# A change to a kernel

A Trainium2 kernel in raw Bass. Each change is traced through the code before it is run; then its result is given, and at the end why.

## The inputs

The reference program's inputs, by name, type and shape:

~~~text
x: float32 [6250, 256]
src: int32 [100000]
dst: int32 [100000]
edge_weight1: float32 [100000, 1]
L0_gnn_mW1: float32 [513, 256]
L0_gnn_mb1: float32 [256]
L0_gnn_ln_g: float32 [256]
L0_gnn_ln_b: float32 [256]
L0_gnn_mW2: float32 [256, 256]
L0_gnn_mb2: float32 [256]
L0_gnn_uW1: float32 [512, 256]
L0_gnn_ub1: float32 [256]
L0_gnn_uW2: float32 [256, 256]
L0_gnn_ub2: float32 [256]
L0_ffn_router_w: float32 [8, 256]
L0_ffn_w1: float32 [8, 256, 256]
L0_ffn_b1: float32 [8, 256]
L0_ffn_w2: float32 [8, 256, 256]
L0_ffn_b2: float32 [8, 256]
~~~

## The kernel

This version passes the check below. Parts that the changes do not touch are left out, as marked.

~~~python
from contextlib import ExitStack
import numpy as np
import concourse.bass as bass
from concourse import mybir
from concourse.alu_op_type import AluOpType as ALU
f32, bf16, i32 = mybir.dt.float32, mybir.dt.bfloat16, mybir.dt.int32
i16 = mybir.dt.int16
ACT = mybir.ActivationFunctionType
AX = mybir.AxisListType
P = 128
N, D, E, X = 6250, 256, 100000, 8
KC = D // P
NB = 125
BK = N // NB
# ... lines 15 to 17 left out
GC = 50
NG = EC // GC
SB = 10
NS = GC // SB
# ... lines 22 to 28 left out
TB = 4
# ... lines 30 to 43 left out
assert BK * NB == N and EC * NB == E and NG * GC == EC and NS * SB == GC
# ... lines 45 to 47 left out
CB = 2
NC = GC // CB
# ... lines 50 to 77 left out
    last = (n - 1) // unroll
# ... lines 79 to 93 left out
def wait(eng, sem, value):
    if isinstance(value, int) and value <= 0:
        return
    eng.wait_ge(sem, value)
# ... lines 98 to 101 left out
def gnn_moe_kernel(nc, x, src, dst, edge_w, mW1, mb1, ln_g, ln_b, mW2, mb2, uW1, ub1, uW2, ub2,
                   router_w, w1, b1, w2, b2, out):
    ctx = ExitStack()
    with ctx:
        def sb(name, shape, dt=f32):
            return ctx.enter_context(nc.sbuf_tensor(name, shape, dt))
        def sem(name):
            return ctx.enter_context(nc.semaphore(name))
# ... lines 110 to 134 left out
        ps = ctx.enter_context(nc.psum_tensor("ps", [P, 8, 512], f32))
        at = [0]
        def cut(floats, shape=None, dt=f32, restart=False, **dims):
# ... lines 138 to 155 left out
        nch, lc, before, delta, step_of, lcp, fresh = [chunks() for _ in range(7)]
        sel = [chunks() for _ in range(2)]
        ring_end = RI * SB * (P + 2 * LO)
# ... lines 159 to 164 left out
        hi1 = cut(RI * SB * P, "p (r c n) -> p r c n", r=RI, c=SB)
        lov = cut(RI * SB * 2 * LO, "p (r c f n) -> p r c f n", r=RI, c=SB, n=LO)
        assert at[0] == ring_end
        lo1 = cut(2 * SB * LO // 2, "p (r c n) -> p r c n", dt=bf16, r=2, c=SB)
        prod = cut(2 * GC // NS * BK, "p (r c b) -> p r c b", r=2, c=SB)
        val = cut(EC * 2, "p (c f) -> p c f", f=2)
        onesf = cut(P)
        onesh = cut(P // 2, dt=bf16)
        trib = cut(P // 2, dt=bf16)
        pick = cut(NC, dt=bf16)[:, 0:2 * NC - 1]
        ahead = cut(NC + 1, dt=bf16)[:, 0:NC]
# ... lines 176 to 201 left out
        tt = cut(NG * BK // 2, "p (g b) -> p g b", dt=bf16, g=NG)
# ... lines 203 to 205 left out
        def one_hot(g):
            flat = ohb[:, g * GC * BK:(g + 1) * GC * BK] if g < NG - 1 else ohl[:, 0:GC * BK]
            return flat.rearrange("p (c b) -> p c b", c=GC)
        prods = prod.rearrange("p r c b -> p (r c b)")
# ... lines 210 to 222 left out
        W2g = ring[:, 8 * TF + KC * D:8 * TF + 2 * KC * D].rearrange("p (k n) -> p k n", k=KC)
        assert 8 * TF + 2 * KC * D <= ring_end
        passed_pool = sem("passed_pool")
        passed_dve = sem("passed_dve")
        passed_act = sem("passed_act")
        src_in = sem("src_in")
        edges_in = sem("edges_in")
        x_in = sem("x_in")
        w_in = sem("w_in")
        w2_in = sem("w2_in")
        consts = sem("consts")
        zeros_set = sem("zeros_set")
        zeros_out = sem("zeros_out")
        pads_set = sem("pads_set")
        rk = sem("vector_chain")
        tri_ready = sem("tri_ready")
        oh_ready = sem("block_one_hots")
        cnt_ps = sem("counts_summed")
        tt_ps = sem("column_counts")
        tt_ready = sem("column_counts_copied")
        lc_ready = sem("chunk_starts")
        blk_ready = sem("blk_ready")
        blk_out = sem("blk_out")
        blk_in = sem("blk_in")
# ... lines 247 to 252 stand in the diff
        sorted_ps = sem("columns_sorted")
        staged = sem("chunks_staged")
        stat_mean = sem("row_means")
        stat_sq = sem("row_spreads")
        scat = [sem(f"scattered{i}") for i in range(RG)]
        scat_done = sem("scat_done")
        recl_in = sem("records_in")
        rows_ready = sem("rows_ready")
        rows_out = sem("rows_out")
        cols_ready = sem("columns_ready")
        cols_tr = sem("columns_turned")
        rel_copied = sem("rel_copied")
        dst_copied = sem("dst_copied")
        var_ready = sem("var_ready")
        std_ready = sem("std_ready")
        wcol_ready = sem("wcol_ready")
        wcol_out = sem("wcol_out")
        wcol_in = sem("wcol_in")
        w2g_ready = sem("w2g_ready")
        w2m_ready = sem("w2m_ready")
        bias_set = sem("bias_set")
        bias_ready = sem("bias_parts")
        hn_coef = sem("hn_coefficients")
        hn_ready = sem("hn_ready")
        hn_tr = sem("hn_tr")
        hnT_ready = sem("hnT_ready")
        ab_ready = sem("ab_ready")
# ... lines 280 to 285 left out
        u_ps = sem("u_ps")
        u_copied = sem("u_copied")
        u_stored = [sem("u_stored0"), sem("u_stored1")]
        LATE = BK - NG * NS // 2
        MID = BK - 2
        uouts = [uout, prods[:, 0:KC * 2 * NB].rearrange("p (k u n) -> p k u n", k=KC, u=2)]
        def late(t):
            return t >= BK - LATE
# ... lines 294 to 303 left out
        with nc.Block() as block:
            @block.sync
            def _(sp):
# ... lines 307 to 345 left out
                for t in range(BK - LATE):
                    stores(t)
                sp.wait_ge(sorted_ps, EC // SB)
                sp.dma_start(W2raw.rearrange("p (k n) -> p k n", k=KC),
                             mW2.rearrange("(k p) n -> p k n", p=P)).then_inc(w2_in, 16)
                for t in range(BK - LATE, MID):
# ... lines 352 to 372 left out
            def _(pool):
# ... lines 374 to 378 left out
                nc.gpsimd.memset(onesh, 1.0).then_inc(consts, 1)
                nc.gpsimd.memset(pick, 0.0).then_inc(consts, 1)
                nc.gpsimd.memset(ahead, 0.0).then_inc(consts, 1)
                nc.gpsimd.memset(tt[0:65], 0.0).then_inc(consts, 1)
# ... lines 383 to 400 left out
                    pool.wait_ge(bias_set, made[0])
                pool.wait_ge(w_in, 16 * 8)
                o, h = slice(0, 1), slice(0, 65)
                after(nc.gpsimd.tensor_copy(wcp[o, 0], w1c[o]))
                after(nc.gpsimd.tensor_tensor(w1c[o], w1c[o], wcp[o, 0], ALU.subtract))
                after(nc.gpsimd.tensor_copy(wcp[o, 1], w1c[o]))
                after(nc.gpsimd.tensor_tensor(w1c[o], w1c[o], wcp[o, 1], ALU.subtract))
                nc.gpsimd.tensor_copy(wcp[o, 2], w1c[o]).then_inc(wcol_ready, 1)
                after(nc.gpsimd.memset(mbp[h], 0.0))
                for k in range(3):
                    row = slice(32 * k, 32 * k + 1)
                    after(nc.gpsimd.tensor_copy(part[h], mb1b[h]))
                    nc.gpsimd.tensor_copy(mbp[row], part[row]).then_inc(bias_ready, 1)
                    pool.wait_ge(bias_ready, k + 1)
                    if k < 2:
                        after(nc.gpsimd.tensor_tensor(mb1b[h], mb1b[h], part[h], ALU.subtract))
                pool.wait_ge(home_ready, 1)
                pool.wait_ge(zeros_out, 64)
                for g in range(NG):
                    i = g % RG
                    pool.wait_ge(staged, g + 1)
                    for k in range(KQ):
                        m = (g + 1) * NS + k // 3
                        if m < NG * NS and k % 3 == 0:
# ... lines 425 to 430 stand in the diff
                for i in range(RG):
                    pool.wait_ge(scat[i], 16 * KQ * (NG // RG))
                for p in TPARTS:
                    nc.gpsimd.dma_start(recl[p], recd[0:CH, :].rearrange("(t r) f -> t (r f)", t=TP)[p]).then_inc(recl_in, 16)
                pool.sem_inc(scat_done, 1)
                nc.gpsimd.memset(tabrow[:, 0:PADT], 0).then_inc(pads_set, 1)
                nc.gpsimd.memset(tabdve[:, 0:PADD], 0).then_inc(pads_set, 1)
            @block.vector
            def _(dve):
                done = [0]
                def link(ins):
                    done[0] += 1
                    ins.then_inc(rk, 1)
                    dve.wait_ge(rk, done[0])
                v = nc.vector
                def block_one_hots(g):
                    cols = blkf[e, g * GC:(g + 1) * GC]
                    v.tensor_tensor(one_hot(g)[e], cols.unsqueeze(2).to_broadcast([NB, GC, BK]),
                                    iota_f[e, 0:BK].unsqueeze(1).to_broadcast([NB, GC, BK]),
                                    ALU.is_equal).then_inc(oh_ready, 1)
                dve.wait_ge(src_in, 16)
                link(v.tensor_copy(srcf[e], srci[e]))
                link(v.tensor_scalar(blkf[e], srcf[e], -float(NB // 2), 1.0 / NB, ALU.add, ALU.mult))
                link(v.tensor_scalar(blkf[e], blkf[e], RND, None, ALU.add))
# ... lines 455 to 460 left out
                v.tensor_copy(ahead[0:NC, :], tri[0:NC, 0:NC]).then_inc(tri_ready, 1)
                v.tensor_copy(trib, tri).then_inc(tri_ready, 1)
                for p in (32, 64):
                    v.memset(ahead[p:p + 1, :], float(CQ)).then_inc(tri_ready, 1)
                dve.wait_ge(edges_in, 32)
                link(v.scalar_tensor_tensor(out=relf[e], in0=blkf[e], scalar=-float(NB), in1=srcf[e],
                                            op0=ALU.mult, op1=ALU.add))
                link(v.tensor_scalar(relf[e], relf[e], 1.0, float(1 << 13), ALU.add, ALU.mult))
# ... lines 469 to 480 left out
                link(v.tensor_tensor_scan(lc.rearrange("p g b -> p (g b)"), fresh.rearrange("p g b -> p (g b)"),
                                          nch.rearrange("p g b -> p (g b)"), 0.0, ALU.mult, ALU.add))
# ... lines 483 to 487 left out
                v.tensor_copy(tt[32:33], step_of[32:33, :, 0:BK]).then_inc(lc_ready, 1)
                v.tensor_tensor(tt[64:65], lc[64:65, :, 0:BK], step_of[64:65, :, 0:BK], ALU.subtract).then_inc(lc_ready, 1)
# ... lines 490 to 493 left out
                link(v.tensor_tensor(tot, before[:, NG - 1, 0:BK], nch[:, NG - 1, 0:BK], ALU.add))
                link(v.tensor_scalar(ntilei, tot, float(CT - 1), None, ALU.add))
                link(v.tensor_scalar(ntilei, ntilei, 5, None, ALU.arith_shift_right))
                link(v.tensor_copy(ntile, ntilei))
                link(v.tensor_tensor_scan(start, onesf[:, 0:BK], ntile, 0.0, ALU.mult, ALU.add))
                link(v.tensor_tensor(start, start, ntile, ALU.subtract))
                ge = cmp.rearrange("p (k b) -> p k b", k=TABP)
                link(v.tensor_tensor(ge, start.unsqueeze(1).to_broadcast([P, TABP, BK]),
                                     gidx.unsqueeze(2).to_broadcast([P, TABP, BK]), ALU.is_le))
                link(v.tensor_reduce(out=tblk, in_=ge, axis=AX.X, op=ALU.add))
                v.tensor_scalar(tblki[:, 0], tblk, -1.0, float(3 * D), ALU.add, ALU.mult).then_inc(blk_ready, 1)
                v.tensor_scalar(tblki[:, 1], tblk, -1.0, float(D), ALU.add, ALU.mult).then_inc(blk_ready, 1)
                link(v.tensor_tensor(delta, before, lc, ALU.subtract))
                link(v.tensor_scalar(start, start, float(CT), None, ALU.mult))
                link(v.tensor_tensor(delta[:, :, 0:BK], delta[:, :, 0:BK], start.unsqueeze(1).to_broadcast([P, NG, BK]), ALU.add))
                link(v.tensor_copy(delta[:, :, BK], spare))
                link(v.tensor_copy(step_of[:, :, 0], delta[:, :, 0]))
                link(v.tensor_tensor(step_of[:, :, 1:BX], delta[:, :, 1:BX], delta[:, :, 0:BK], ALU.subtract))
                link(v.tensor_scalar(lcp, lc, pidn[:, 0:1], None, ALU.subtract))
                for k in range(KQ):
                    link(v.scalar_tensor_tensor(out=sel[k % 2], in0=lcp, scalar=float(P * k), in1=step_of,
                                                op0=ALU.is_le, op1=ALU.mult))
                    link(v.tensor_reduce(out=dsum[:, :, k], in_=sel[k % 2], axis=AX.X, op=ALU.add))
                link(v.tensor_tensor(home, dsum, jj, ALU.add))
                dve.sem_inc(home_ready, 1)
# ... lines 519 to 534 stand in the diff
                    link(v.tensor_scalar(ti[e], qi[e], 9, 2, ALU.arith_shift_right, ALU.logical_shift_left))
                    link(v.tensor_scalar(loi[e], qi[e], CQ - 1, None, ALU.bitwise_and))
                def split_b():
                    link(v.tensor_copy(hif[e], hii[e]))
                    link(v.tensor_tensor(lof[e], loi[e], ti[e], ALU.add))
                def operands(g, s):
                    m = g * NS + s
                    r = m % RI
                    wait(dve, sorted_ps, m - RI + 1)
                    wait(dve, lov_ready, m - 1)
                    wait(dve, w_ready, m - 1)
                    cols = slice(s * SB, (s + 1) * SB)
                    v.tensor_tensor(lo1[e, m % 2], lof[e, cols].unsqueeze(2).to_broadcast([NB, SB, LO]),
                                    iota_f[e, 0:LO].unsqueeze(1).to_broadcast([NB, SB, LO]), ALU.is_equal).then_inc(lo_ready, 1)
                    v.tensor_tensor(hi1[e, r], hif[e, cols].unsqueeze(2).to_broadcast([NB, SB, P]),
                                    iota_f[e, :].unsqueeze(1).to_broadcast([NB, SB, P]), ALU.is_equal).then_inc(rk, 1)
                    done[0] += 1
                    dve.wait_ge(lo_ready, m + 1)
                    v.tensor_tensor(lov[e, r, :, 0, :], lo1[e, m % 2],
                                    val[e, g * GC + s * SB:g * GC + (s + 1) * SB, 0:1].to_broadcast([NB, SB, LO]),
                                    ALU.mult).then_inc(lov_ready, 1)
                def second(t):
                    dve.wait_ge(b_copied, 2 * (t + 1))
                    wait(dve, c3_ready, t)
                    v.tensor_tensor(atmp[e], ps[e, ab_bank(t), 0:D], ablk[e, t, 0], ALU.subtract).then_inc(a_taken, 1)
                def third(t):
                    dve.wait_ge(c2_ready, t + 1)
                    v.tensor_tensor(ablk[e, t, 2], atmp[e], ablk[e, t, 1], ALU.subtract).then_inc(c3_ready, 1)
                def node_parts(m):
                    if m % 2 == 1 and m >= 3:
                        second((m - 3) // 2)
                    if m % 2 == 0 and m >= 4:
                        third((m - 4) // 2)
                dve.wait_ge(bias_ready, 3)
                dve.wait_ge(stat_sq, BK)
# ... lines 570 to 596 stand in the diff
                dve.wait_ge(w2_in, 16)
                for k in range(KC):
                    v.tensor_scalar(W2g[:, k], W2raw[:, k * D:(k + 1) * D], lng[:, k:k + 1], None,
                                    ALU.mult).then_inc(w2g_ready, 1)
                    v.tensor_scalar(lnbb[:, k], onesf, lnb[:, k:k + 1], None, ALU.mult).then_inc(w2g_ready, 1)
                dve.wait_ge(w2m_ready, 1)
                for k in range(KC):
                    v.scalar_tensor_tensor(out=W2c[:, k], in0=ps[:, 0, 0:D], scalar=-1.0 / D, in1=W2g[:, k],
                                           op0=ALU.mult, op1=ALU.add)
                link(v.tensor_tensor(b2c[:, :], b2c[:, :], ps[:, 1, 0:D], ALU.add))
                for t in range(BK - 5, MID):
                    third(t - 1)
                    second(t)
                dve.wait_ge(recl_in, 32)
                pairs = recl.rearrange("p (n f) -> p n f", f=2)
                link(v.tensor_copy(packi, pairs[:, :, 0]))
                link(v.tensor_scalar(relt.bitcast(i32), packi, 13, None, ALU.arith_shift_right))
                link(v.tensor_scalar(packi, packi, (1 << 13) - 1, None, ALU.bitwise_and))
                link(v.tensor_copy(dstt, packi))
                link(v.tensor_scalar(relt, relt.bitcast(i32), -1.0, None, ALU.add))
                dve.sem_inc(cols_ready, 1)
                v.tensor_copy(rowf[:, 0], relt).then_inc(rows_ready, 1)
                link(v.tensor_copy(rowf[:, 1], pairs[:, :, 1]))
                dve.sem_inc(rows_ready, 1)
                link(v.tensor_tensor(wres, pairs[:, :, 1], rowf[:, 1], ALU.subtract))
# ... lines 622 to 634 left out
            def _(act):
                for h in range(2):
                    act.wait_ge(tt_ps, NG // 2 * (h + 1))
                    nc.scalar.activation(tt[0:NC, NG // 2 * h:NG // 2 * (h + 1), :],
# ... lines 639 to 651 left out
                def turned(t):
                    act.wait_ge(hn_tr, t + 1)
                    nc.scalar.activation(agg[:, t, 0:KC * NB], ps[:, u_bank(t), 0:KC * NB], ACT.Copy).then_inc(hnT_ready, 1)
                def update_half(t):
                    act.wait_ge(u_ps, t + 1)
# ... lines 657 to 660 left out
                def halves(t):
                    act.wait_ge(ab_ready, t + 1)
                    act.wait_ge(rank_taken, NS * (min((3 * D * (t + 1) - 1) // (GC * BK), NG - 2) + 1))
# ... lines 664 to 668 left out
                def weights(m):
                    wait(act, sorted_ps, m - RI + 1)
                    act.wait_ge(lo_ready, m + 1)
                    for c in range(SB):
                        last = nc.scalar.activation(lov[e, m % RI, c, 1, :], lo1[e, m % 2, c, :], ACT.Copy,
                                                    scale=val[e, m * SB + c, 1:2])
# ... lines 675 to 691 left out
                for m in range(NG * NS):
                    if m + 1 < NG * NS:
                        weights(m + 1)
                    if m % NS == NS - 1:
                        g = m // NS
# ... lines 697 to 702 left out
                        turned(t)
                        if t > 0:
                            second(t - 1)
                    else:
                        normal(t + 1)
                        update_half(t)
                        halves(t)
                normal(BK - LATE + 1)
                turned(BK - LATE)
                for t in range(BK - LATE, BK):
                    if t == MID:
                        act.wait_ge(cols_tr, 1)
                        for h in range(2):
                            nc.scalar.activation(rec[:, :, 0].rearrange("p (t k) -> p k t", k=TR)[:, 4 * h:4 * h + 4, :],
                                                 ps[:, h, 0:4 * TP].rearrange("p (k t) -> p k t", k=4),
                                                 ACT.Copy).then_inc(rel_copied, 1)
                    if t + 1 < BK:
                        turned(t + 1)
                    second(t - 1)
                    if t + 2 < BK:
                        normal(t + 2)
                    update_half(t)
                    halves(t)
                second(BK - 1)
# ... lines 727 to 749 stand in the diff
                    h, at_g = g // (NG // 2), g % (NG // 2) * BK
                    for c in range(GC):
                        w = NC - 1 - c // CB
                        last = t_.matmul(ps[0:NC, 6 + h, at_g:at_g + BK], pick[e, w:w + NC], one_hot(g)[e, c, :],
                                         start=(c == 0), stop=(c == GC - 1))
                    last.then_inc(tt_ps, 1)
                for h in range(2):
                    pe.wait_ge(tt_ready, h + 1)
                    t_.matmul(ps[:, h, 0:NG // 2 * BK], onesh[0:NC, :],
                              tt[0:NC, NG // 2 * h:NG // 2 * (h + 1), :].rearrange("p g b -> p (g b)"),
                              start=True, stop=True).then_inc(cnt_ps, 1)
                def turn(t):
                    pe.wait_ge(hn_ready, t + 1)
                    if not late(t - 1):
                        wait(pe, u_copied, t)
                    elif late(t - 2):
                        pe.wait_ge(u_copied, t - 1)
                    else:
                        pe.wait_ge(staged, NG)
                    for k in range(KC):
                        last = t_.transpose(ps[:, u_bank(t), k * NB:(k + 1) * NB], agg[e, t, k * P:(k + 1) * P], ident[e, e])
                    last.then_inc(hn_tr, 1)
                def products(t):
                    hT = agg[:, t, 0:KC * NB].rearrange("p (k n) -> p k n", k=KC)
                    pe.wait_ge(hnT_ready, t + 1)
                    for f in range(KC):
                        for k in range(KC):
                            last = t_.matmul(ps[:, u_bank(t), D + f * NB:D + (f + 1) * NB], uW1h[:, k, f * P:(f + 1) * P], hT[:, k, :],
                                             start=(k == 0), stop=(k == KC - 1))
                    last.then_inc(u_ps, 1)
                    last = t - late(t - 1)
                    wait(pe, a_taken, last)
                    wait(pe, b_copied, 2 * last)
                    for k in range(KC):
                        t_.matmul(ps[e, ab_bank(t), :], hT[:, k, :], W1ab[:, k, :], start=(k == 0), stop=False)
# ... lines 785 to 797 stand in the diff
                        pe.wait_ge(lov_ready, m + 1)
                        pe.wait_ge(w_ready, m + 1)
                        r = m % RI
                        for c in range(SB):
                            last = t_.matmul(ps[:, 5, 0:2 * LO], hi1[e, r, c, :],
                                             lov[e, r, c].rearrange("p f n -> p (f n)"),
                                             start=(s + c == 0), stop=(s * SB + c == GC - 1))
                        last.then_inc(sorted_ps, 1)
                        if m % 2 == 0:
# ... lines 807 to 812 stand in the diff
                    products(t)
                pe.wait_ge(w2g_ready, 2 * KC)
                for k in range(KC):
                    nc.tensor.matmul(ps[:, 0, 0:D], onesf, W2g[:, k], start=(k == 0), stop=(k == KC - 1))
                for k in range(KC):
                    last = nc.tensor.matmul(ps[:, 1, 0:D], lnbb[:, k], W2raw[:, k * D:(k + 1) * D],
                                            start=(k == 0), stop=(k == KC - 1))
                last.then_inc(w2m_ready, 1)
                for t in range(BK - 5, MID):
                    turn(t + 1)
                    products(t)
                pe.wait_ge(cols_ready, 1)
                for q, cols in enumerate((relt, dstt)):
                    for k in range(TR):
                        last = t_.transpose(ps[:, 2 * q + k // 4, k % 4 * TP:(k % 4 + 1) * TP], cols[:, k * P:(k + 1) * P],
                                            ident[0:TP, 0:TP])
                    last.then_inc(cols_tr, 1)
                for t in range(MID, BK):
                    if t + 1 < BK:
                        turn(t + 1)
                    products(t)
                pe.wait_ge(dst_copied, 2)
        RE, RB, RS, RT, RO, RQ = 4, 8, 8, 4, 2, 8
        LP, LS, LX, LC, LM, LZ, LG = 1, 2, 4, 5, 8, 9, 10
        NB8 = 4
# ... lines 838 to 854 left out
        def messages():
            n_pairs, n_tails = PAIRS, TAILS
            own = []
            def sem(name):
                own.append(nc.alloc_semaphore(name=name))
                return own[-1]
# ... lines 861 to 875 left out
            with nc.Block() as block:
                @block.sync
                def _(sp):
                    def step(m):
                        r = m.mod(RO)
                        wait(sp, pe_steps, m.of(TB, TB - RO * TB))
                        cols = bass.ds(m.of(2 * TB * P), 2 * TB * P)
                        sp.dma_start(ohT[0:NB, r], srcd[0, cols].partition_broadcast(NB)).then_inc(rows_in[r], 16)
                        sp.dma_start(ohT[NB:P, r], wtd[:, cols]).then_inc(rows_in[r], 16)
                    pipeline(sp, n_tails, 0, RO, step, peel=2)
                @block.gpsimd
                def _(pool):
                    def gather(m):
# ... lines 889 to 892 left out
                        for u in range(2):
                            c = (r * 2 + u)
                            pool.indirect_dma_start(bg[:, r, u, :], None, dstd,
                                                    bass.IndirectOffsetOnAxis(ap=stage_i[:, c:c + 1], axis=0)).then_inc(gath[r], 16)
# ... lines 897 to 901 left out
                def _(dve):
# ... lines 903 to 915 left out
                    def norm(b, k, last):
# ... lines 917 to 924 left out
                        if k == 0:
                            ins = v.scalar_tensor_tensor(out=tmp, in0=ssum[:, now], scalar=1.0 / D ** 2, in1=ssum[:, now],
                                                         op0=ALU.mult, op1=ALU.mult)
                        elif k == 1:
                            ins = v.scalar_tensor_tensor(out=var, in0=ssq[:, now], scalar=1.0 / D, in1=tmp,
                                                         op0=ALU.mult, op1=ALU.subtract)
                        elif k == 2:
                            ins = v.tensor_scalar(var, var, 0.0, EPS, ALU.max, ALU.add)
                        elif k == 3:
                            ins = v.tensor_scalar(seed, var.bitcast(i32), 1, None, ALU.arith_shift_right)
                        elif k == 4:
                            ins = v.tensor_scalar(y.bitcast(i32), seed, -1.0, MAGIC, ALU.mult, ALU.add)
                        elif k == 5:
                            ins = v.tensor_scalar(hvar, var, -0.5, None, ALU.mult)
                        elif t == 0:
                            ins = v.tensor_tensor(tmp, y, y, ALU.mult)
                        elif t == 1:
                            ins = v.tensor_tensor(tmp, tmp, hvar, ALU.mult)
                        else:
                            ins = v.scalar_tensor_tensor(out=y, in0=tmp, scalar=1.5, in1=y, op0=ALU.add, op1=ALU.mult)
# ... lines 945 to 959 left out
                    def step(m):
# ... lines 961 to 979 left out
                        if z.within(n_pairs):
# ... lines 981 to 983 left out
                            for u in range(2):
                                last = v.scalar_tensor_tensor(out=zb[:, u], in0=ps[:, 5 + s, u * D:(u + 1) * D],
                                                              scalar=rstd[:, z.mod(RQ), u:u + 1], in1=b2c[:, :],
                                                              op0=ALU.mult, op1=ALU.add)
# ... lines 988 to 994 left out
                        if z.within(n_pairs):
                            v.tensor_tensor(eh[:, z.mod(RE)], iota_n[:, :].unsqueeze(1).to_broadcast([P, 2, NB]),
                                            rec[:, bass.ds(z.of(2), 2), 0:1].to_broadcast([P, 2, NB]),
# ... lines 998 to 1033 left out
                def _(pe):
                    t_ = nc.tensor
                    regs = [t_.alloc_register(f"block_of_tile{j}") for j in range(16)]
                    offs = [None] * 16
                    ablkf = ablk[:, :, :, :].rearrange("p b k n -> p (b k n)")
                    def enter(it):
                        if isinstance(it, int) and 8 * it >= n_pairs:
                            return
                        t_.load(regs, tabrow[0:1, bass.ds(it * 16 + PADT, 16)])
                        offs[:] = [t_.snap(r, min_val=0, max_val=(BK - 1) * 3 * D) for r in regs]
                    def step(m):
                        if m.within(n_pairs):
# ... lines 1046 to 1049 left out
                            for u in range(2):
                                o = offs[2 * m.mod(8) + u]
                                c = (2 * m.mod(TB) + u) * P
                                for k in range(3):
                                    last = t_.matmul(ps[:, 1 + s, u * D:(u + 1) * D], ohT[:, m.mod(8) // TB, c:c + P],
                                                     ablkf[:, bass.ds(o + k * D, D)], start=(k == 0), stop=(k == 2))
                        a = m - LM
                        if a.within(n_pairs):
# ... lines 1058 to 1060 left out
                            for u in range(2):
                                for k in range(KC):
                                    last = t_.matmul(ps[:, 5 + s, u * D:(u + 1) * D], sT[:, a.mod(RT), u, k], W2c[:, k],
                                                     start=(k == 0), stop=(k == KC - 1))
                        a = m - LX
                        if a.within(n_pairs):
# ... lines 1067 to 1069 left out
                            for u in range(2):
                                for k in range(KC):
                                    c = (u * KC + k) * P
                                    last = t_.transpose(ps[:, 3 + s, c:c + P], sa[:, a.mod(RS), u, k * P:(k + 1) * P], ident[:, :])
                        a = m - LG
                        if a.within(n_pairs):
# ... lines 1076 to 1078 left out
                            for u in range(2):
                                last = t_.matmul(ps[0:NB, (7, 0)[a.mod(2)], u * D:(u + 1) * D], eh[:, a.mod(RE), u], msg[:, a.mod(2), u],
# ... lines 1081 to 1117 left out
        cut(0, restart=True)
# ... lines 1119 to 1167 left out
        with nc.Block() as block:
# ... lines 1169 to 1217 left out
            def _(dve):
                v = nc.vector
                v.tensor_scalar(xscale[n_], mv1[n_, :, 1], 1.0, None, ALU.add).then_inc(xcoef, 1)
                v.scalar_tensor_tensor(out=xshift[n_], in0=mv1[n_, :, 0], scalar=-1.0, in1=mv1[n_, :, 1],
                                       op0=ALU.mult, op1=ALU.mult).then_inc(xcoef, 1)
                dve.wait_ge(xcoef, 2)
                def step(m):
                    s = m.mod(RP)
                    a = m - UT
                    if a.within(NP2):
                        dve.wait_ge(rstd3_ready, a.of(1, 1))
                        both = bass.ds(a.of(2), 2)
                        v.scalar_tensor_tensor(out=mv3[n_, both, 0], in0=pair3[a.mod(2)][n_, :, 0], scalar=-1.0,
                                               in1=mv3[n_, both, 1], op0=ALU.mult, op1=ALU.mult).then_inc(mv3_ready, 1)
# ... lines 1232 to 1260 left out
                    if m.within(NP2):
                        dve.wait_ge(xp_in[s], m.per(RP, 32, 32))
                        for u in range(2):
                            t = bass.ds(m.of(2, u), 1)
                            last = v.scalar_tensor_tensor(out=xh[m.mod(RH)][n_, u], in0=xp[s][n_, u], scalar=xscale[n_, t],
                                                          in1=ub2b[n_, :], op0=ALU.mult, op1=ALU.add)
# ... lines 1267 to 1312 left out
            def _(pe):
                t_ = nc.tensor
                pe.wait_ge(uw_in, 64)
                for k in range(KC):
                    last = t_.transpose(ps[:, 7, k * X:(k + 1) * X], rwr[0:X, k * P:(k + 1) * P], ident[0:X, 0:X])
                last.then_inc(rw_tr, 1)
                pe.wait_ge(rwT_ready, 1)
                def transposes(bank, rows, done):
                    for u in range(2):
                        for k in range(KC):
                            c = k * 2 * NB + u * NB
                            last = t_.transpose(ps[:, bank, c:c + NB], rows[n_, u, k * P:(k + 1) * P], ident[n_, n_])
                    last.then_inc(done, 1)
                def step(m):
# ... lines 1327 to 1332 left out
                    if a.within(NP2):
                        pe.wait_ge(y1_ready, a.of(1, 1))
                        wait(pe, x1_ready, a.of(1, 0))
                        for u in range(2):
                            for k in range(KC):
                                last = t_.matmul(ps[n_, 4, u * D:(u + 1) * D], y1T[a.mod(RP)][:, k, u * NB:(u + 1) * NB], uW2s[:, k],
# ... lines 1339 to 1341 left out
                    if a.within(NP2):
                        pe.wait_ge(aggT_ready, a.of(1, 1))
                        wait(pe, y1b_ready, a.of(1, 0))
                        for f in range(KC):
                            for k in range(KC):
                                last = t_.matmul(ps[:, 2, f * 2 * NB:(f + 1) * 2 * NB], uW1s[:, k, f * P:(f + 1) * P],
# ... lines 1348 to 1350 left out
                    if a.within(NP2):
                        pe.wait_ge(tT_ready, a.of(1, 1))
                        wait(pe, lg_ready, a.of(1, 0))
                        for u in range(2):
                            for k in range(KC):
                                last = t_.matmul(ps[n_, 5, u * X:(u + 1) * X], tT[a.mod(2)][:, k, u * NB:(u + 1) * NB], rws[:, k],
# ... lines 1357 to 1364 left out
        cut(0, restart=True)
# ... lines 1366 to 1391 left out
        with nc.Block() as block:
# ... lines 1393 to 1413 left out
            def _(dve):
                v = nc.vector
                done = [0]
                def link(ins):
                    done[0] += 1
                    ins.then_inc(tk, 1)
                    dve.wait_ge(tk, done[0])
                def wide(a):
                    return a[n_].unsqueeze(2).to_broadcast([NB, BK, X])
                iow = iox[n_].unsqueeze(1).to_broadcast([NB, BK, X])
                dve.wait_ge(iox_ready, 6)
                link(v.tensor_reduce(out=m1[n_], in_=lg[n_], axis=AX.X, op=ALU.max))
                v.tensor_tensor(lg[n_], lg[n_], wide(m1), ALU.subtract).then_inc(sh_ready, 1)
                dve.wait_ge(ex_ready, 1)
                link(v.tensor_reduce(out=rsum[n_], in_=pr[n_], axis=AX.X, op=ALU.add))
                link(v.reciprocal(rsum[n_], rsum[n_]))
                link(v.tensor_tensor(pr[n_], pr[n_], wide(rsum), ALU.mult))
                for top, oh in ((m1, oh1), (m2, oh2)):
                    link(v.tensor_reduce(out=top[n_], in_=pr[n_], axis=AX.X, op=ALU.max))
                    link(v.tensor_tensor(cand[n_], pr[n_], wide(top), ALU.is_lt))
                    link(v.scalar_tensor_tensor(out=cand[n_], in0=cand[n_], scalar=float(X), in1=iow,
                                                op0=ALU.mult, op1=ALU.add))
                    link(v.tensor_reduce(out=isel[n_], in_=cand[n_], axis=AX.X, op=ALU.min))
                    link(v.tensor_tensor(oh[n_], iow, wide(isel), ALU.is_equal))
                    if oh is oh1:
                        link(v.scalar_tensor_tensor(out=pr[n_], in0=oh[n_], scalar=-2.0, in1=pr[n_],
                                                    op0=ALU.mult, op1=ALU.add))
# ... lines 1441 to 1443 left out
                link(v.tensor_tensor(m1[n_], m1[n_], rsum[n_], ALU.mult))
                link(v.tensor_tensor(m2[n_], m2[n_], rsum[n_], ALU.mult))
                for k, oh in ((0, oh1), (1, oh2)):
                    link(v.tensor_copy(taken[n_, :, k, :], oh[n_].rearrange("p t e -> p e t")))
                v.tensor_reduce(out=xcnt[n_], in_=taken[n_].rearrange("p e k t -> p e (k t)"), axis=AX.X,
                                op=ALU.add).then_inc(xcnt_ready, 1)
                takf, slotf = (a.rearrange("p e k t -> p (e k t)") for a in (taken[n_], slot[n_]))
                link(v.tensor_tensor_scan(slotf, onex[n_], takf, 0.0, ALU.mult, ALU.add))
# ... lines 1452 to 1455 left out
                link(v.tensor_tensor_scan(xstart, onex[:, 0:X], xtiles, 0.0, ALU.mult, ALU.add))
                link(v.tensor_tensor(xstart, xstart, xtiles, ALU.subtract))
                link(v.tensor_scalar(xcmp, xstart, pidx, None, ALU.is_le))
                link(v.tensor_reduce(out=xtab, in_=xcmp, axis=AX.X, op=ALU.add))
                v.tensor_scalar(xtabi, xtab, -1.0, float(D), ALU.add, ALU.mult).then_inc(xtab_ready, 1)
                link(v.tensor_scalar(xbase[n_], xstart[n_], float(P), -1.0, ALU.mult, ALU.add))
# ... lines 1462 to 1464 left out
                link(v.tensor_tensor(slot[n_].rearrange("p e k t -> p e (k t)"), slot[n_].rearrange("p e k t -> p e (k t)"),
                                     xbase[n_].unsqueeze(2).to_broadcast([NB, X, K2 * BK]), ALU.add))
                link(v.tensor_tensor(slotf, slotf, takf, ALU.mult))
                link(v.tensor_reduce(out=xposf[n_].rearrange("p k t -> p (k t)"),
                                     in_=slot[n_].rearrange("p e k t -> p (k t) e"), axis=AX.X, op=ALU.add))
# ... lines 1470 to 1475 left out
            def _(pe):
                t_ = nc.tensor
                pe.wait_ge(xcnt_ready, 1)
                t_.matmul(ps[:, 4, 0:X], tri2[n_, :], xcnt[n_], start=True, stop=True).then_inc(xpre_ready, 1)
                t_.matmul(ps[:, 5, 0:X], ones2[n_], xcnt[n_], start=True, stop=True).then_inc(xpre_ready, 1)
# ... lines 1481 to 1483 left out
        cut(0, restart=True)
# ... lines 1485 to 1512 left out
        with nc.Block() as block:
# ... lines 1514 to 1523 left out
            def _(pool):
# ... lines 1525 to 1528 left out
                def route(m):
                    r = m.mod(RS)
                    wait_apart(pool, ts_ready, m.of(1, 1), passed_pool)
                    for k in range(K2):
                        pool.indirect_dma_start(xsd, bass.IndirectOffsetOnAxis(ap=tslot[:, r, k:k + 1], axis=0),
                                                ts[:, r, k], None).then_inc(ts_out[r], 16)
                pipeline(pool, BK, 0, RS, route)
                def step(m):
                    y = m - L2
                    if y.within(XP):
                        r = y.mod(RY)
                        wait_apart(pool, yb_ready, y.of(1, 1), passed_pool)
                        for u in range(2):
                            pool.indirect_dma_start(yd, bass.IndirectOffsetOnAxis(ap=xsr[:, y.mod(RX), u, D:XW], axis=0),
# ... lines 1543 to 1547 left out
            def _(dve):
                v = nc.vector
                def route(m):
# ... lines 1551 to 1554 left out
                    v.tensor_scalar(ts[n_, r, :, 0:D], agg[n_, t, :].to_broadcast([NB, K2, D]),
                                    mv3[n_, t, 1], mv3[n_, t, 0], ALU.mult, ALU.add).then_inc(ts_parts, 1)
# ... lines 1557 to 1610 left out
            def _(pe):
                t_ = nc.tensor
                regs = [t_.alloc_register(f"expert_of_tile{j}") for j in range(2 * (RX + L2))]
                offs = [None] * (2 * (RX + L2))
                def enter(it):
                    for j in range(2 * L2):
                        t_.reg_mov(regs[j], 0 if isinstance(it, int) and it == 0 else regs[2 * RX + j])
                    t_.load(regs[2 * L2:], tabrow[0:1, bass.ds(it * (2 * RX) + PADT, 2 * RX)])
                    offs[:] = [t_.snap(r, min_val=0, max_val=(X - 1) * D) for r in regs]
                def step(m):
                    b = m.c % RX if isinstance(m.it, int) else m.c - RX
                    if m.within(XP):
# ... lines 1623 to 1625 left out
                        for u in range(2):
                            for k in range(KC):
                                c = (u * KC + k) * P
                                last = t_.transpose(ps[:, 0, c:c + P], xs[:, r, u, k * P:(k + 1) * P], ident[:, :])
                        last.then_inc(xs_tr, 1)
                    a = m - L1
                    if a.within(XP):
                        pe.wait_ge(xsT_ready, a.of(1, 1))
                        wait(pe, hb_ready, a.of(1, 0))
                        for u in range(2):
                            o = offs[2 * (b + L2 - L1) + u]
                            for k in range(KC):
                                c = (u * KC + k) * P
                                last = t_.matmul(ps[:, 1, u * D:(u + 1) * D], xsT[:, a.mod(2), c:c + P], w1f[:, k, bass.ds(o, D)],
# ... lines 1640 to 1642 left out
                    if a.within(XP):
                        pe.wait_ge(hT_ready, a.of(1, 1))
                        wait(pe, yb_ready, a.of(1, 0))
                        for u in range(2):
                            o = offs[2 * b + u]
                            for k in range(KC):
                                c = (u * KC + k) * P
                                last = t_.matmul(ps[:, 3, u * D:(u + 1) * D], hT[:, a.mod(2), c:c + P], w2f[:, k, bass.ds(o, D)],
# ... lines 1651 to 1653 left out
                    if a.within(XP):
                        pe.wait_ge(hg_ready, a.of(1, 1))
                        wait(pe, hT_ready, a.of(1, 0))
                        for u in range(2):
                            for k in range(KC):
                                c = (u * KC + k) * P
                                last = t_.transpose(ps[:, 2, c:c + P], hg[:, a.mod(2), u, k * P:(k + 1) * P], ident[:, :])
# ... lines 1661 to 1663 left out
        cut(0, restart=True)
# ... lines 1665 to 1669 left out
        with nc.Block() as block:
# ... lines 1671 to 1692 left out
            def _(dve):
                v = nc.vector
                def step(m):
# ... lines 1696 to 1698 left out
                    for k in range(K2):
                        for u in range(2):
# ... lines 1701 to 1704 left out
                            v.scalar_tensor_tensor(out=acc[n_, r, u], in0=yin[n_, r, u, k], scalar=(m1, m2)[k][n_, t],
                                                   in1=before, op0=ALU.mult, op1=ALU.add).then_inc(acc_add, 1)
# ... lines 1707 to 1723 left out
~~~

## The check

Each version is built for the chip and then run in the instruction-level simulator with its race detector on. The run must end, and the outputs must be finite and agree with the reference within bounds. A version can fail by a data race, a semaphore race, a deadlock, NaN or inf, wrong values, a read of memory that it has not written, or a refusal by the build. The simulator fills memory that was never written with NaN and refuses most reads of bytes that still belong to an earlier tile.

## Change 1, to the kernel above

~~~diff
--- before.py
+++ after.py
@@ -247,6 +247,7 @@
         home_ready = sem("chunk_homes")
         rank_ps = sem("positions_summed")
         rank_taken = sem("positions_taken")
+        pos_ready = sem("positions_added_up")
         lo_ready = sem("low_one_hots")
         lov_ready = sem("sort_operands")
         w_ready = sem("sort_weights")
@@ -425,6 +426,9 @@
                             pool.wait_ge(sorted_ps, m + 1)
                         elif m < NG * NS and k % 3 == 1:
                             pool.wait_ge(ab_ready if m % 2 else hn_tr, m // 2 + 1)
+                        elif g == NG - 1 and k > 0:
+                            t = BK - LATE + (k - 1) // 3
+                            pool.wait_ge((u_ps, ab_ready, hn_tr)[(k - 1) % 3], (t + 1, t + 1, t + 3)[(k - 1) % 3])
                         nc.gpsimd.indirect_dma_start(
                             recd, bass.IndirectOffsetOnAxis(ap=home[:, g, k:k + 1], axis=0),
                             stage[:, i, k * CF:(k + 1) * CF], None).then_inc(scat[i], 16)
@@ -519,16 +523,18 @@
                 qi, hii, ti, loi = small
                 pos, hif, lof = spot
                 made = [0]
-                def positions(g):
-                    dve.wait_ge(rank_ps, g + 1)
-                    for s in range(NS + 1):
-                        if s < NS:
-                            v.tensor_tensor(prod[e, s % 2], one_hot(g)[e, s * SB:(s + 1) * SB, :],
-                                            ps[e, s, 0:SB * BK].rearrange("p (c b) -> p c b", c=SB),
-                                            ALU.mult).then_inc(rank_taken, 1)
-                        if s > 0:
-                            dve.wait_ge(rank_taken, g * NS + s)
-                            link(v.tensor_reduce(out=pos[e, (s - 1) * SB:s * SB], in_=prod[e, (s - 1) % 2], axis=AX.X, op=ALU.add))
+                def take(g, s):
+                    m = g * NS + s
+                    dve.wait_ge(rank_ps, m + 1)
+                    wait(dve, pos_ready, m - 1)
+                    v.tensor_tensor(prod[e, s % 2], one_hot(g)[e, s * SB:(s + 1) * SB, :],
+                                    ps[e, s, 0:SB * BK].rearrange("p (c b) -> p c b", c=SB),
+                                    ALU.mult).then_inc(rank_taken, 1)
+                def add_up(g, s):
+                    dve.wait_ge(rank_taken, g * NS + s + 1)
+                    v.tensor_reduce(out=pos[e, s * SB:(s + 1) * SB], in_=prod[e, s % 2], axis=AX.X, op=ALU.add).then_inc(pos_ready, 1)
+                def whole(g):
+                    dve.wait_ge(pos_ready, (g + 1) * NS)
                     link(v.tensor_copy(qi[e], pos[e]))
                 def split_a():
                     link(v.tensor_scalar(hii[e], qi[e], 2, P - 1, ALU.arith_shift_right, ALU.bitwise_and))
@@ -570,27 +576,39 @@
                 link(v.tensor_scalar(mv1[e, :, 0], negm[e], -1.0, None, ALU.mult))
                 link(v.tensor_scalar(mv1[e, :, 1], sqs[e], 1.0 / D, None, ALU.mult))
                 v.tensor_scalar(mv1[e, :, 1], mv1[e, :, 1], EPS, None, ALU.add).then_inc(var_ready, 1)
-                positions(0)
+                for s in range(NS):
+                    take(0, s)
+                    if s > 1:
+                        add_up(0, s - 2)
+                add_up(0, NS - 2)
+                add_up(0, NS - 1)
+                whole(0)
                 dve.wait_ge(std_ready, 1)
                 link(v.reciprocal(mv1[e, :, 1], mv1[e, :, 1]))
                 v.tensor_tensor(sqs[e], negm[e], mv1[e, :, 1], ALU.mult).then_inc(hn_coef, 1)
                 split_a()
                 split_b()
                 for g in range(NG):
-                    for s in range(NS - 2):
+                    more = g + 1 < NG
+                    for s in range(NS):
                         operands(g, s)
+                        if more and s < NS - 2:
+                            if s > 0:
+                                add_up(g + 1, s - 1)
+                            take(g + 1, s)
                         node_parts(g * NS + s)
-                    if g + 1 < NG:
-                        positions(g + 1)
-                    operands(g, NS - 2)
-                    node_parts(g * NS + NS - 2)
-                    if g + 1 < NG:
-                        split_a()
-                    operands(g, NS - 1)
-                    node_parts(g * NS + NS - 1)
-                    if g + 1 < NG:
-                        dve.wait_ge(lov_ready, (g + 1) * NS)
-                        split_b()
+                        if more and s == NS - 3:
+                            take(g + 1, NS - 2)
+                        if more and s == NS - 2:
+                            add_up(g + 1, NS - 3)
+                            take(g + 1, NS - 1)
+                            add_up(g + 1, NS - 2)
+                            add_up(g + 1, NS - 1)
+                            whole(g + 1)
+                            split_a()
+                        if more and s == NS - 1:
+                            dve.wait_ge(lov_ready, (g + 1) * NS)
+                            split_b()
                 for t in range(BK - LATE - 1, BK - 5):
                     third(t - 1)
                     second(t)
@@ -727,23 +745,19 @@
             @block.tensor
             def _(pe):
                 t_ = nc.tensor
-                def position_sums(g):
-                    wait(pe, rank_taken, g * NS)
-                    for s in range(NS):
-                        for j in range(s * NS, s * NS + NS):
-                            t_.matmul(ps[:, s, (j - s * NS) * CB * BK:(j + 1 - s * NS) * CB * BK],
-                                      ahead[0:65, j:j + 1].to_broadcast([65, P]),
-                                      tt[0:65, g, :].unsqueeze(1).to_broadcast([65, CB, BK]), start=(j == s * NS), stop=False)
-                    for s in range(NS):
-                        cols = ps[:, s, 0:SB * BK].rearrange("p (c r b) -> p c r b", r=CB, b=BK)
-                        t_.matmul(cols[:, :, 1, :], onesh[e, :],
-                                  one_hot(g)[e, s * SB:(s + 1) * SB, :].rearrange("p (c r) b -> p c r b", r=CB)[:, :, 0, :],
-                                  start=False, stop=False)
-                    for s in range(NS):
-                        last = t_.matmul(ps[:, s, 0:SB * BK], trib[e, :],
-                                         one_hot(g)[e, s * SB:(s + 1) * SB, :].rearrange("p c b -> p (c b)"),
-                                         start=False, stop=True)
-                    last.then_inc(rank_ps, 1)
+                def position_sums(g, s):
+                    wait(pe, rank_taken, (g - 1) * NS + s + 1)
+                    for j in range(s * NS, s * NS + NS):
+                        t_.matmul(ps[:, s, (j - s * NS) * CB * BK:(j + 1 - s * NS) * CB * BK],
+                                  ahead[0:65, j:j + 1].to_broadcast([65, P]),
+                                  tt[0:65, g, :].unsqueeze(1).to_broadcast([65, CB, BK]), start=(j == s * NS), stop=False)
+                    cols = ps[:, s, 0:SB * BK].rearrange("p (c r b) -> p c r b", r=CB, b=BK)
+                    t_.matmul(cols[:, :, 1, :], onesh[e, :],
+                              one_hot(g)[e, s * SB:(s + 1) * SB, :].rearrange("p (c r) b -> p c r b", r=CB)[:, :, 0, :],
+                              start=False, stop=False)
+                    t_.matmul(ps[:, s, 0:SB * BK], trib[e, :],
+                              one_hot(g)[e, s * SB:(s + 1) * SB, :].rearrange("p c b -> p (c b)"),
+                              start=False, stop=True).then_inc(rank_ps, 1)
                 pe.wait_ge(consts, 14)
                 for g in range(NG):
                     pe.wait_ge(oh_ready, g + 1)
@@ -785,13 +799,13 @@
                     t_.matmul(ps[e, ab_bank(t), 0:D], onesh[0:65, e], mbp[0:65], start=False, stop=True).then_inc(ab_ready, 1)
                 pe.wait_ge(tri_ready, 4)
                 pe.wait_ge(lc_ready, 2)
-                position_sums(0)
+                for g in range(2):
+                    for s in range(NS):
+                        position_sums(g, s)
                 pe.wait_ge(u_in, 16)
                 pe.wait_ge(w_in, 16 * 8)
                 pe.wait_ge(bias_ready, 3)
                 for g in range(NG):
-                    if g + 1 < NG:
-                        position_sums(g + 1)
                     wait(pe, staged, g)
                     for s in range(NS):
                         m = g * NS + s
@@ -807,6 +821,10 @@
                             turn(m // 2)
                         else:
                             products(m // 2)
+                        if g + 2 < NG and s > 0:
+                            position_sums(g + 2, s - 1)
+                    if g + 2 < NG:
+                        position_sums(g + 2, NS - 1)
                 turn(BK - LATE)
                 for t in range(BK - LATE, BK - 5):
                     turn(t + 1)
~~~

### Trace

1. The diff hunk by hunk.
 - Semaphore `pos_ready` is added.
 - Pool's scatter loop gains an `elif` for the last group, with waits on `u_ps`, `ab_ready` and `hn_tr`.
 - On Vector, `positions(g)` becomes `take`, `add_up` and `whole`. They touch PSUM banks 0 to 4, the two slots of `prod`, `pos`, `rank_ps`, `rank_taken` and `pos_ready`.
 - Vector's opening `positions(0)` becomes a loop of `take` and `add_up`, and the main loop is re-interleaved.
 - On Tensor, `position_sums(g, s)` works per bank, with `rank_ps` counted per bank instead of per group.
 - Tensor's opening call becomes two groups, and the later calls run two groups ahead.

2. Constants. N = 6250 and NB = 125 give BK = 50. E = 100000 gives EC = 800, GC = 50 gives NG = 16, and SB = 10 gives NS = 5. CB = 2 gives NC = 25. LATE = 50 - 80 // 2 = 10, so BK - LATE = 40, and MID = 48.

3. The new semaphore. Who increments `pos_ready`? Its name first appears in this diff. The only increment is in `add_up`: `v.tensor_reduce(out=pos[e, s * SB:(s + 1) * SB], ...).then_inc(pos_ready, 1)`, on Vector. It is waited on in `take` (`wait(dve, pos_ready, m - 1)`) and in `whole` (`(g + 1) * NS`), both also on Vector. So each such wait must find its reduces issued earlier in Vector's own stream.

4. Pool hunk. For g = 15, m is at least 80, so the first two branches are false and the new one is taken for k > 0. At k = 1, t = 40 and the wait is `u_ps` >= 41, met by `products(40)` in Tensor's tail. At k = 2 it is `ab_ready` >= 41, and at k = 3 `hn_tr` >= 43, met by `turn(42)`. KQ is set on an unseen line; its value bounds the largest t. Does Tensor need the last scatter before those points? In the printed lines `turn` waits on `hn_ready`, `u_copied` and `staged`, and `products` on `hnT_ready`, `a_taken` and `b_copied`. None of these is raised by the last scatter. Vector's wait on `recl_in` comes after `second(47)`. For t in the low forties no printed cycle appears.

5. Tensor's new waits. `wait(pe, rank_taken, (g - 1) * NS + s + 1)` gives s - 4 for g = 0, at most 0, which the helper skips. For g = 1 it gives 1 to 5, so bank s is rewritten only after `take(0, s)` has read it. For g = 15, s = 4 it is 75, the count after `take(14, 4)`. `rank_ps` reaches m + 1 on the last matmul of bank s, and `take` waits for exactly m + 1. Matmuls complete in program order by the Trainium skill's TensorE page, so that count names the right bank. The groups in one bank are serial, so the `start` flag clears no open sum.

6. The one-hots under `ablk`. ACT's `halves` waits for `rank_taken` at NS * (group + 1). Counts still rise in (g, s) order, and each `take` follows the sums that read the same one-hot, so the meaning of that count is unchanged.

7. The opening loop on Vector, by hand. The lines are `for s in range(NS): take(0, s)` followed by `if s > 1: add_up(0, s - 2)`.
 - s = 0: `take(0, 0)`, m = 0, waits `rank_ps` >= 1. The `pos_ready` value is -1 and is skipped. It writes `prod` slot 0. No `add_up`.
 - s = 1: `take(0, 1)`, m = 1, waits `rank_ps` >= 2. The value is 0 and is skipped. It writes slot 1. No `add_up`, since 1 > 1 is false.
 - s = 2: `take(0, 2)`, m = 2, waits `rank_ps` >= 3, then `wait(dve, pos_ready, 1)`.

 The helper returns early only for `value <= 0`, so a real `eng.wait_ge(pos_ready, 1)` is emitted.

8. Can that wait be met? The first increment is in `add_up(0, 0)`, which is called after `take(0, 2)` returns, in the same s = 2 trip. It therefore stands behind the wait in Vector's stream. The Trainium skill's overview says each engine has its own instruction stream with its own program counter, and its PSUM page calls the VectorE queue strict FIFO. The reduce cannot pass the wait. `pos_ready` stays at 0 and Vector stops there on every schedule.

9. Is the wait perhaps looser than slot reuse needs? `prod` has `r=2` slots, and m = 2 writes slot 0, which `add_up(0, 0)` has not yet read. So m - 1 = 1 is the right count for the two slots, and the fault is that the opening order runs one step too far ahead of it.

10. Spread of the stall. `rank_taken` stops at 2. Tensor passes `position_sums(1, 0)` and `(1, 1)`, then waits for 3 in `position_sums(1, 2)` for ever. `hn_coef` and the sort operands never come, so nothing further is sorted or staged, and Pool waits on `staged`. No other engine raises `pos_ready`.

11. The main loop for comparison, g = 0, taking `pos_ready` as 5 on entry.
 - s = 0: `take(1, 0)`, m = 5, needs 4.
 - s = 1: `add_up(1, 0)` gives 6; `take(1, 1)` needs 5.
 - s = 2: `add_up(1, 1)` gives 7; `take(1, 2)` needs 6, and `take(1, 3)` needs 7.
 - s = 3: `add_up(1, 2)` gives 8; `take(1, 4)` needs 8; then both remaining reduces, and `whole(1)` needs 10.

 Every wait there has its increments ahead of it, so the loop closes. Only the opening is out of order.

12. Weighing. Operand shapes and engines are those of the removed code, so no build rule is newly touched. Before the stall, slots 0 and 1 are each written once by `take`, and no wrong value reaches an output. The self-wait in `take(0, 2)` is certain on every schedule and is met early in the first block. The forecast is a hang: Vector waits for an increment that it would issue itself later, and Tensor waits behind Vector.

Verdict before the run: it deadlocks (chance of passing: 2 in 100).

### Result

The version deadlocked.

~~~text
DeadlockException: Deadlock detected!
simulate(): machine quiescent with 54 timeline(s) still parked — deadlock:
  core 0 I-1357: parked on SemWait { wait: SyncWait { sync_type: semaphore, id: 125, ant_name: Some("positions_added_up"), wait_mode: sem_ge_imm, wait_value: Some(1), wait_reg: None }, receive_overhead_ns: 7 }
  core 0 I-3125: parked on SemWait { wait: SyncWait { sync_type: semaphore, id: 154, ant_name: Some("hn_coefficients"), wait_mode: sem_ge_imm, wait_value: Some(1), wait_reg: None }, receive_overhead_ns: 8 }
[cut]
~~~

## Trying a fix

Steps 7 and 8 found this fault: I-1357 is the wait for `positions_added_up` >= 1 inside `take(0, 2)`, and I-3125's wait for `hn_coefficients` >= 1 is the stall of step 10. The repair must issue `add_up(0, s - 2)` before `take(0, s)`, keeping the two-slot guard.

~~~diff
--- before.py
+++ after.py
@@ -578,7 +578,7 @@
                 v.tensor_scalar(mv1[e, :, 1], mv1[e, :, 1], EPS, None, ALU.add).then_inc(var_ready, 1)
                 for s in range(NS):
-                    take(0, s)
                     if s > 1:
                         add_up(0, s - 2)
+                    take(0, s)
                 add_up(0, NS - 2)
                 add_up(0, NS - 1)
~~~

`take(0, 2)`, `take(0, 3)` and `take(0, 4)` now find 1, 2 and 3 reduces ahead of them, exactly what they wait for. The two closing reduces bring `pos_ready` to 5 for `whole(0)`. At group borders `s % 2` repeats slot 0, because NS is odd, but `whole` has already waited for every reduce. The main risk is Pool's new waits: KQ is unseen, and the stall hid them. Chance of passing: 85 in 100.

The patched version passed the check.

The run confirms that the reordered opening closes the deadlock and that the change as a whole passes; the patched version was not run on a chip. The patch cures the fault and adds no wait: `pos_ready` still guards both slots of `prod`. It gives up no part of the change. The printed main loop needs no like repair. Pool's waits passed with the rest, but no run tested that hunk alone.

## Why change 1 failed

The deciding rule is that an engine cannot meet its own wait with an increment that it issues later. It rests on the code and on the Trainium skill's statements that each engine has its own instruction stream and that VectorE's queue is strict FIFO. By that rule a chip would hang as well (not run). Before the change, `link` waited for each reduce before the next write to its `prod` slot.

The trace in hindsight. The trace had the cause right as well as the outcome. Steps 7 and 8 decided it, with the hand run of s = 0, 1, 2, and they hold. Step 11 holds too and shows the order that the opening lacked. Step 4 rested partly on `KQ`, which is left out. The deadlocked run does not reach that branch; the patched version, whose difference lies only in the opening loop, leaves it unchanged and passes.

To carry over. When an engine waits on a semaphore that only its own instructions raise, as for slot reuse between a producer and a consumer, run the opening trips by hand as well as the steady loop, and check that enough increments for each wait are issued earlier in that engine's stream.
